# A change to a kernel

A Trainium2 kernel in Tile for eight cores. Each change is traced through the code before it is run; then its result is given, and at the end why.

## The inputs

From the reference program:

~~~python
kernel_name = 'mk_vit_tower_cls_d1_tok_img768_r4_ffe6b0'
~~~

The reference program's inputs, by name, type and shape, before any split over the cores:

~~~text
x: bfloat16 [8, 3, 128, 128]
cls_tok: bfloat16 [1, 1, 192]
L0_tok_W: bfloat16 [768, 192]
L0_tok_b: bfloat16 [192]
L0_tok_positions: bfloat16 [1, 192, 14, 14]
L0_tok_cls_embedding: bfloat16 [1, 1, 192]
L0_attn_Wqr: bfloat16 [192, 192]
L0_attn_Wqi: bfloat16 [192, 192]
L0_attn_Wkr: bfloat16 [192, 192]
L0_attn_Wki: bfloat16 [192, 192]
L0_attn_Wv: bfloat16 [192, 192]
L0_ffn_attn_q: bfloat16 [4, 192, 768]
L0_ffn_attn_k: bfloat16 [4, 192, 768]
L0_ffn_attn_v: bfloat16 [4, 192, 768]
L0_ffn_attn_o: bfloat16 [4, 768, 192]
L0_ffn_ffn_wi: bfloat16 [4, 192, 768]
L0_ffn_ffn_wo: bfloat16 [4, 768, 192]
L0_ffn_ln1: bfloat16 [4, 192]
L0_ffn_ln2: bfloat16 [4, 192]
L0_ffn_ln_f: bfloat16 [192]
L0_ffn_rel_emb: bfloat16 [32, 12]
L0_ffn_gate_w: bfloat16 [2, 192, 8]
L0_ffn_moe_w1: bfloat16 [2, 8, 192, 768]
L0_ffn_moe_w2: bfloat16 [2, 8, 768, 192]
~~~

## The kernel

This version passes the check below.

~~~python
import ml_dtypes
import numpy as np
import concourse.bass as bass
from concourse import mybir
BF = mybir.dt.bfloat16
F32 = mybir.dt.float32
AF = mybir.ActivationFunctionType
OP = mybir.AluOpType
AX = mybir.AxisListType
ET = mybir.EngineType
N = 66
D = 192
H = 12
L = 4
E = 8
FF = 768
NEG_BUCKETS = [0, 1, 2, 3, 4, 5, 6, 7, 8, 8, 8, 8, 9, 9, 9, 9, 10, 10, 10, 10, 10, 10, 10] + [11] * 9 + [12] * 14 + [13] * 18 + [14] * 2
POS_BUCKETS = [0] + [b + 16 for b in NEG_BUCKETS[1:]]
def input_shard_spec():
    return {"x": (("core_a", "core_b", "hbm"), None, None, None)}
def _consts():
    oh = np.zeros((32, 262), np.float32)
    for i in range(131):
        d = i - 65
        b = POS_BUCKETS[d] if d >= 0 else NEG_BUCKETS[-d]
        oh[b, i] = 1.0
        oh[b, 131 + 130 - i] = 1.0
    c = np.zeros((128, 268), np.float32)
    c[:, 0:128] = np.eye(128)
    for j in range(N):
        c[j, 128 + N - 1 - j] = 1.0
    c[0, 194] = 1.0
    c[1, 195] = 1.0
    c[2, 196 : 194 + N] = 1.0
    c[0:N, 260:268] = np.arange(8)
    return c.astype(ml_dtypes.bfloat16), oh.astype(ml_dtypes.bfloat16)
def kernel(tc, ins, outs):
    nc = tc.nc
    out = outs[0]
    cst_np, oh_np = _consts()
    cst_d = nc.inline_tensor(cst_np, name="cst")
    oh_d = nc.inline_tensor(oh_np, name="oh")
    idf_d = nc.inline_tensor(np.eye(96, dtype=np.float32), name="idf")
    scr = nc.dram_tensor("bias_scr", [12, 262], BF)
    with (
        tc.tile_pool(name="w", bufs=1) as wp,
        tc.tile_pool(name="lw", bufs=3) as lwp,
        tc.tile_pool(name="mw", bufs=8) as mwp,
        tc.tile_pool(name="sb", bufs=2) as sp,
        tc.tile_pool(name="ph", bufs=1, space=bass.MemoryType.PSUM) as php,
        tc.tile_pool(name="pw", bufs=1, space=bass.MemoryType.PSUM) as pwp,
        tc.tile_pool(name="pa", bufs=6, space=bass.MemoryType.PSUM) as pap,
    ):
        with tc.manual_schedule(engines={ET.PE, ET.Activation, ET.DVE, ET.Pool, ET.SP}):
            mine = _body(tc, nc, ins, scr, cst_d, oh_d, idf_d, wp, lwp, mwp, sp, php, pwp, pap)
        every = mwp.tile([33, 8, 2 * D], BF, name="every", tag="w1")
        with tc.collective(replica_groups=[list(range(8))], shared_outs=[every[:]], sems=1) as cc:
            (recv,) = cc.sems
            inc = cc.remote_dma_broadcast_einops(every[:], mine[:], remote_sem=recv, repeat="R p f -> S p R f")
            cc.wait_inc(recv, inc, acquire=[every[:]])
        nc.sync.dma_start(out=out[:, :, :].rearrange("r (p s) f -> p r (s f)", s=2), in_=every[:])
def _body(tc, nc, ins, scr, cst_d, oh_d, idf_d, wp, lwp, mwp, sp, php, pwp, pap):
    V, S, G, T = nc.vector, nc.scalar, nc.gpsimd, nc.tensor
    def ps(shape, dt=F32):
        return pap.tile(shape, dt, name="pa", tag="pa")
    def wt(shape, name, dt=BF):
        return wp.tile(shape, dt, name=name)
    def st(shape, name, dt=F32):
        return sp.tile(shape, dt, name=name, tag=name)
    def mm(o, lhsT, rhs, start=False, stop=True):
        T.matmul(o, lhsT, rhs, start=start, stop=stop, skip_group_check=True)
    x2 = wt([96, 1032], "x2")
    xin = ins["x"]
    def load_x(r, c, eng):
        eng.dma_start(
            out=x2[r * 48 + c * 16 : r * 48 + (c + 1) * 16, 8 - 8 * r : 1032 - 8 * r].rearrange("p (a w) -> p a w", a=8),
            in_=xin[0, c, :, :].rearrange("(a i) w -> i a w", i=16),
        )
    wtok = wt([96, 8, D], "wtok")
    wtv = ins["L0_tok_W"][:, :].rearrange("(p r j) d -> r p j d", j=8, r=2)
    cst = wt([128, 268], "cst_sb")
    posf = wt([96, 2, 14, 14], "posf")
    rows = wt([3, D], "rows")
    relb = wt([32, H], "relb")
    oh = wt([32, 262], "oh_sb")
    lnr = wt([9, D], "lnr")
    idf = wt([96, 96], "idf_sb", F32)
    for c in range(3):
        load_x(0, c, nc.sync)
    for c in range(3):
        load_x(1, c, nc.scalar)
    nc.sync.dma_start(out=wtok[0:48], in_=wtv[0])
    nc.scalar.dma_start(out=wtok[48:96], in_=wtv[1])
    nc.sync.dma_start(out=cst[:], in_=cst_d[:])
    nc.scalar.dma_start(out=posf[:], in_=ins["L0_tok_positions"][0].rearrange("(c p) a b -> p c a b", p=96))
    aw = {}
    for i, nm in enumerate(("Wqr", "Wqi", "Wkr", "Wki", "Wv")):
        aw[nm] = wt([96, 2, D], "aw" + nm)
        (nc.sync, nc.scalar)[i == 1].dma_start(out=aw[nm][:], in_=ins["L0_attn_" + nm][:, :].rearrange("(c p) d -> p c d", p=96))
    S.preload_act_table_set("natural_log_exp_and_others")
    G.dma_start(out=rows[0:1, :], in_=ins["cls_tok"][0, :, :])
    G.dma_start(out=rows[1:2, :], in_=ins["L0_tok_cls_embedding"][0, :, :])
    G.dma_start(out=rows[2:3, :], in_=ins["L0_tok_b"][:].unsqueeze(0))
    G.dma_start(out=relb[:], in_=ins["L0_ffn_rel_emb"][:, :])
    G.dma_start(out=oh[:], in_=oh_d[:])
    G.dma_start(out=lnr[0:4, :], in_=ins["L0_ffn_ln1"][:, :])
    G.dma_start(out=lnr[4:8, :], in_=ins["L0_ffn_ln2"][:, :])
    G.dma_start(out=lnr[8:9, :], in_=ins["L0_ffn_ln_f"][:].unsqueeze(0))
    G.dma_start(out=idf[:], in_=idf_d[:])
    gw = {}
    for m in range(2):
        gw[2 * m + 1] = wt([96, 2, E], f"gw{m}")
        G.dma_start(out=gw[2 * m + 1][:], in_=ins["L0_ffn_gate_w"][m].rearrange("(c p) e -> p c e", p=96))
    wq, wk, wv, wo, wi, wf = [], [], [], [], [], []
    w1, w2 = {}, {}
    for l in range(L):
        for lst, nm, key in ((wq, "wq", "attn_q"), (wk, "wk", "attn_k"), (wv, "wv", "attn_v")):
            t = lwp.tile([96, 2, FF], BF, name=f"{nm}{l}", tag=nm)
            nc.sync.dma_start(out=t[:], in_=ins["L0_ffn_" + key][l].rearrange("(c p) f -> p c f", p=96))
            lst.append(t)
        t = lwp.tile([128, 6, D], BF, name=f"wo{l}", tag="wo")
        nc.sync.dma_start(out=t[:], in_=ins["L0_ffn_attn_o"][l].rearrange("(t p) d -> p t d", p=128))
        wo.append(t)
        t = lwp.tile([96, 2, FF], BF, name=f"wi{l}", tag="wi")
        nc.sync.dma_start(out=t[:], in_=ins["L0_ffn_ffn_wi"][l].rearrange("(c p) f -> p c f", p=96))
        wi.append(t)
        t = lwp.tile([128, 3, 2 * D], BF, name=f"wf{l}", tag="wf")
        nc.sync.dma_start(out=t[:], in_=ins["L0_ffn_ffn_wo"][l].rearrange("(t p s) d -> p t (s d)", p=128, s=2))
        wf.append(t)
        if l in (1, 3):
            m = l // 2
            w1[l], w2[l] = [], []
            for e in range(0, E, 2):
                a = mwp.tile([96, 2, 2, FF], BF, name=f"w1_{m}_{e}", tag="w1")
                b = mwp.tile([128, 2, 3, 2 * D], BF, name=f"w2_{m}_{e}", tag="w2")
                nc.sync.dma_start(out=a[:], in_=ins["L0_ffn_moe_w1"][m, e : e + 2].rearrange("e (c p) f -> p e c f", p=96))
                nc.sync.dma_start(out=b[:], in_=ins["L0_ffn_moe_w2"][m, e : e + 2].rearrange("e (t p s) d -> p e t (s d)", p=128, s=2))
                w1[l] += [a[:, 0], a[:, 1]]
                w2[l] += [b[:, 0], b[:, 1]]
    ident = cst[:, 0:128]
    i66 = cst[0:N, 0:N]
    i96 = cst[0:96, 0:96]
    anti = cst[0:N, 128 : 128 + N]
    sel = cst[0:3, 194 : 194 + N]
    ones = wt([96, 128], "ones")
    V.memset(ones[:], 1.0)
    epst = {}
    for e_ in (1e-5, 1e-6, 1e-11):
        t = wt([128, 1], f"eps{len(epst)}", F32)
        V.memset(t[:], e_)
        epst[e_] = t
    kbd4 = wt([128, 3, 4, N], "kbd4")
    V.memset(kbd4[:], 0.0)
    vm = wt([N, 2, 672], "vm")
    V.memset(vm[:], 0.0)
    ob = wt([N, 672], "ob")
    G.memset(ob[:], 0.0)
    G.memset(ob[:].rearrange("p (i w) -> p i w", w=112)[:, :, 0:16], 1.0)
    kbd, vbd = [], []
    for i in range(2):
        kbd.append(wt([128, 6, 2, N], f"kbd{i}"))
        vbd.append(wt([N, 6, 2, 128], f"vbd{i}"))
    G.memset(kbd[0][:], 0.0)
    G.memset(vbd[0][:], 0.0)
    e01 = wt([N, 2, 128], "e01")
    G.memset(e01[:], 0.0)
    G.memset(e01[:, 0, 0:64], 1.0)
    G.memset(e01[:, 1, 64:128], 1.0)
    posc = wt([96, 2, 14, 8], "posc")
    posr = wt([96, 2, 8, 8], "posr")
    pcv = posc[:].rearrange("p c a (b g) -> p (c a) b g", g=4)
    pfv = posf[:].rearrange("p c a (b g) -> p (c a) b g", g=7)
    V.tensor_copy(out=pcv[:, :, :, 0:1], in_=pfv[:, :, :, 0:1])
    V.tensor_copy(out=pcv[:, :, :, 1:4], in_=pfv[:, :, :, 1:6:2])
    psrc = posc[:].rearrange("p c (b a) g -> p (c b) a g", a=7)
    pdst = posr[:].rearrange("p c (b a) g -> p (c b) a g", a=4)
    V.tensor_copy(out=pdst[:, :, 0:1, :], in_=psrc[:, :, 0:1, :])
    V.tensor_copy(out=pdst[:, :, 1:4, :], in_=psrc[:, :, 1:6:2, :])
    hT0 = php.tile([96, 2, N], F32, name="hT", tag="hT")
    for j in range(8):
        for c in range(2):
            mm(hT0[:, c, 2:N], wtok[:, j, c * 96 : (c + 1) * 96], x2[:, 8 + j : 8 + j + 1009 : 16], start=(j == 0 and c == 0))
    for c in range(2):
        mm(hT0[:, c, 2:N], i96, posr[:, c].rearrange("p a b -> p (a b)"))
    for c in range(2):
        mm(hT0[:, c, :], rows[:, c * 96 : (c + 1) * 96], sel)
    wQ1 = wt([96, 2, H, 32], "wQ1")
    wQ2 = wt([96, 2, H, 32], "wQ2")
    wK1 = wt([96, 2, H, 32], "wK1")
    wVT = wt([96, 2, D], "wVT")
    def transp(nm):
        tp = ps([96, 2, D], BF)
        for c in range(2):
            for o in range(2):
                T.transpose(tp[:, c, o * 96 : (o + 1) * 96], aw[nm][:, o, c * 96 : (c + 1) * 96], i96)
        return tp, tp[:].rearrange("p c (h d) -> p c h d", d=16)
    def chain(ssum, parts, eps, scale, nm, cols=N):
        lg = st([parts, cols], "lg" + nm)
        S.activation(lg[:], ssum, AF.Ln, bias=epst[eps][0:parts, :], scale=scale)
        rs = st([parts, cols], "rs" + nm)
        S.activation(rs[:], lg[:], AF.Exp, scale=-0.5)
        return rs
    def mean_sub(hb, raw, dt, nm):
        ms = ps([96, N])
        for c in range(2):
            mm(ms[:], ones[:, 0:96], hb[:, c, :], start=(c == 0))
        hc = st([96, 2, N], "hc" + nm, dt)
        V.scalar_tensor_tensor(hc[:], ms[:].unsqueeze(1).to_broadcast([96, 2, N]), -1.0 / D, raw[:], op0=OP.mult, op1=OP.add)
        return hc
    def sumsq(sq):
        ss = ps([128, N])
        for c in range(2):
            mm(ss[:], ones[:], sq[:, c, :], start=(c == 0))
        return ss
    raw0 = sp.tile([96, 2, N], F32, name="raw0", tag="raw0", bufs=1)
    S.copy(raw0[:], hT0[:])
    hb = st([96, 2, N], "hb", BF)
    V.tensor_copy(out=hb[:], in_=hT0[:])
    tp, tpv = transp("Wqr")
    V.tensor_copy(out=wQ1[:, :, :, 0:16], in_=tpv)
    S.mul(wQ2[:, :, :, 16:32], tpv, -1.0)
    hcb = mean_sub(hb, raw0, BF, "a")
    sq = st([96, 2, N], "sq", BF)
    S.activation(sq[:], hcb[:], AF.Square)
    tp, tpv = transp("Wqi")
    V.tensor_copy(out=wQ1[:, :, :, 16:32], in_=tpv)
    S.copy(wQ2[:, :, :, 0:16], tpv)
    ss = ps([128, N])
    for c in range(2):
        mm(ss[:], ones[:], sq[:, c, :], start=(c == 0))
    ssc = ps([N, 1])
    for c in range(2):
        mm(ssc[:], sq[:, c, :], ones[:, 0:1], start=(c == 0))
    tpk, tpkv = transp("Wkr")
    V.tensor_copy(out=wK1[:, :, :, 0:16], in_=tpkv)
    rs = chain(ss[:], 128, 1e-5, 1.0 / D, "")
    rsc = chain(ssc[:], N, 1e-5, 1.0 / D, "c", 1)
    tpk, tpkv = transp("Wki")
    V.tensor_copy(out=wK1[:, :, :, 16:32], in_=tpkv)
    def proj(w, t, c):
        return w[:, c].rearrange("p h d -> p (h d)")[:, t * 128 : (t + 1) * 128]
    k1p = ps([128, 3, N])
    for t in range(3):
        for c in range(2):
            mm(k1p[:, t, :], proj(wK1, t, c), hcb[:, c, :], start=(t == 0 and c == 0))
    for i in range(4):
        sl = slice(i * 32, (i + 1) * 32)
        V.tensor_tensor(kbd4[sl, :, i, :], k1p[sl, :, :], rs[sl, :].unsqueeze(1).to_broadcast([32, 3, N]), op=OP.mult)
    q12p = ps([128, 6, N])
    for i, w in enumerate((wQ1, wQ2)):
        for t in range(3):
            for c in range(2):
                mm(q12p[:, i * 3 + t, :], proj(w, t, c), hcb[:, c, :], start=(i == 0 and t == 0 and c == 0))
    q12 = wt([128, 6, N], "q12")
    S.copy(q12[:], q12p[:])
    tp, _ = transp("Wv")
    S.copy(wVT[:], tp[:])
    lnw_f = wt([96, 2, 9], "lnw_f", F32)
    biasR = wt([N, H, N], "biasR")
    biasT = wt([N, H, N], "biasT")
    srp, sip, zt, szt = [], [], [], []
    parts = (((0, 0, 4), (1, 0, 2)), ((1, 2, 4), (2, 0, 4)))
    for g in range(2):
        pr = []
        for o in (0, 3):
            p_ = ps([N, 6, N])
            col = 0
            for t, a, b in parts[g]:
                mm(p_[:, col : col + b - a, :], q12[:, o + t, :], kbd4[:, t, a:b, :], start=(col == 0))
                col += b - a
            pr.append(p_)
        s1 = st([N, 6, N], "s1")
        S.activation(s1[:], pr[0][:], AF.Square, scale=rsc[:])
        s2 = st([N, 6, N], "s2")
        S.activation(s2[:], pr[1][:], AF.Square, scale=rsc[:])
        z = s1
        V.scalar_tensor_tensor(z[:].rearrange("p a b -> p (a b)"), s1[:].rearrange("p a b -> p (a b)"), 1.6e-17, s2[:].rearrange("p a b -> p (a b)"), op0=OP.max, op1=OP.add)
        zt.append((s1, s2))
        if g == 0:
            v0p = ps([N, D])
            for c in range(2):
                mm(v0p[:], hcb[:, c, :], wVT[:, c, :], start=(c == 0))
            for c in range(2):
                V.tensor_scalar_mul(
                    vm[:, c, :].rearrange("p (i w) -> p i w", w=112)[:, :, 0:16],
                    v0p[:, c * 96 : (c + 1) * 96].rearrange("p (i d) -> p i d", d=16),
                    rsc[:],
                )
    sds = []
    for g in range(2):
        sc, lz = zt[g]
        S.activation(lz[:], sc[:], AF.Ln, scale=0.0625)
        S.activation(sc[:], lz[:], AF.Exp, scale=0.5)
        mx = st([N, 6], "mx")
        V.tensor_reduce(mx[:], sc[:], axis=AX.X, op=OP.max)
        sd = st([N, 6, N], "sd", BF)
        V.tensor_tensor(sd[:], sc[:], mx[:].unsqueeze(2).to_broadcast([N, 6, N]), op=OP.subtract)
        sds.append(sd)
    tb_ps = ps([12, 262])
    T.matmul(tb_ps[:], relb[:], oh[:], start=True, stop=True)
    tb = wt([12, 262], "tb")
    V.tensor_copy(out=tb[:], in_=tb_ps[:])
    G.dma_start(out=scr[:, :], in_=tb[:])
    scr_t = scr[:, :].tensor
    G.dma_start(out=biasR[:], in_=bass.AP(scr_t, 0, [[1, N], [262, H], [1, N]]))
    G.dma_start(out=biasT[:], in_=bass.AP(scr_t, 131, [[1, N], [262, H], [1, N]]))
    G.memset(kbd[1][:], 0.0)
    G.memset(vbd[1][:], 0.0)
    lnp = ps([96, 2, 10], BF)
    for c in range(2):
        T.transpose(lnp[:, c, 0:9], lnr[:, c * 96 : (c + 1) * 96], ident[0:9, 0:9])
    V.tensor_copy(out=lnw_f[:], in_=lnp[:, :, 0:9])
    iota8 = wt([N, 8], "iota8", F32)
    V.tensor_copy(out=iota8[:], in_=cst[0:N, 260:268])
    h1 = wt([96, 2, N], "h1", F32)
    hb = st([96, 2, N], "hb", BF)
    for g in range(2):
        tq = ps([N, 6, N], BF)
        for j in range(6):
            T.transpose(tq[:, j, :], sds[g][:, j, :], i66)
        pt = st([N, 6, N], "pt", BF)
        S.activation(pt[:], tq[:], AF.Exp)
        sm = ps([96, N])
        for j in range(6):
            mm(sm[:], ob[:, j * 96 : (j + 1) * 96], pt[:, j, :], start=(j == 0))
        cx = ps([96, N])
        for j in range(6):
            mm(cx[:], vm[:, g, j * 96 : (j + 1) * 96], pt[:, j, :], start=(j == 0))
        lg = st([96, N], "lg0")
        S.activation(lg[:], sm[:], AF.Ln)
        rc = st([96, N], "rc0")
        S.activation(rc[:], lg[:], AF.Exp, scale=-1.0)
        cn = st([96, N], "cn0")
        V.tensor_tensor(cn[:], cx[:], rc[:], op=OP.mult)
        V.tensor_tensor(h1[:, g, :], cn[:], raw0[:, g, :], op=OP.add)
        V.tensor_copy(out=hb[:, g, :], in_=h1[:, g, :])
    hc = mean_sub(hb, h1, F32, "b")
    hT = php.tile([96, 2, N], F32, name="hT", tag="hT")
    hres = wt([96, 2, N], "hres", F32)
    def lnb(col):
        return lnw_f[:, :, col : col + 1].to_broadcast([96, 2, N])
    def bc(rs, n, parts=128):
        return rs[0:parts, :].unsqueeze(1).to_broadcast([parts, n, N])
    def up(w, nx, t, pst, n_, start):
        for c in range(2):
            mm(pst[:, n_, :], w[:, c, t * 128 : (t + 1) * 128], nx[:, c, :], start=(start and c == 0))
    def upf(w, nx, t, pst, n_, start):
        o = (t // 2) * 256 + t % 2
        for c in range(2):
            mm(pst[:, n_, :], w[:, c, o : o + 255 : 2], nx[:, c, :], start=(start and c == 0))
    def down(w, act, t, n_):
        for c in range(2):
            mm(hT[:, c, :], w[:, t, c * 96 : (c + 1) * 96], act[:, n_, :])
    def downf(w, act, t, n_):
        for c in range(2):
            o = (t % 2) * D + c * 96
            mm(hT[:, c, :], w[:, t // 2, o : o + 96], act[:, n_, :])
    for l in range(L):
        src = hc if l == 0 else hT
        kb, vb = kbd[l % 2], vbd[l % 2]
        hw = st([96, 2, N], "hw", BF)
        V.tensor_tensor(hw[:], src[:], lnb(l), op=OP.mult)
        sq = st([96, 2, N], "sq", BF)
        S.activation(sq[:], src[:], AF.Square)
        ss = ps([128, N])
        qp = ps([128, 6, N])
        kp = ps([128, 6, N])
        for t in range(3):
            up(wq[l], hw, t, qp, t, t == 0)
        for c in range(2):
            mm(ss[:], ones[:], sq[:, c, :], start=(c == 0))
        if l == 0:
            rs = chain(ss[:], 128, 1e-11, (1.0 + 1e-6) / D, "")
            rln = chain(ss[0:96, :], 96, 1e-5, 1.0 / D, "n")
        else:
            rs = chain(ss[:], 128, 1e-6, 1.0 / D, "")
        nx = st([96, 2, N], "nx", BF)
        G.tensor_tensor(nx[:], hw[:], bc(rs, 2, 96), op=OP.mult)
        if l == 0:
            G.tensor_tensor(hres[:], hc[:], bc(rln, 2, 96), op=OP.mult)
        for t in range(3):
            up(wk[l], hw, t, kp, t, t == 0)
        for t in range(3, 6):
            up(wq[l], hw, t, qp, t, False)
        for t in range(3, 6):
            up(wk[l], hw, t, kp, t, False)
        q = st([128, 6, N], "q", BF)
        for g in range(2):
            gs = slice(3 * g, 3 * g + 3)
            V.tensor_tensor(q[:, gs, :], qp[:, gs, :], bc(rs, 3), op=OP.mult)
            for hh in range(2):
                hs = slice(hh * 64, (hh + 1) * 64)
                V.tensor_tensor(kb[hs, gs, hh, :], kp[hs, gs, :], rs[hs, :].unsqueeze(1).to_broadcast([64, 3, N]), op=OP.mult)
        vps = [ps([N, 3, 2, 64]) for _ in range(2)]
        sps = [ps([N, 6, N])]
        mm(sps[0][:], anti, biasR[:, 0:6, :], start=True)
        def vproj(f):
            for c in range(2):
                mm(vps[f][:], nx[:, c, :], wv[l][:, c, f * 384 : (f + 1) * 384], start=(c == 0))
            S.copy(vb[:, f * 3 : (f + 1) * 3, 0, 0:64], vps[f][:, :, 0, :])
            S.copy(vb[:, f * 3 : (f + 1) * 3, 1, 64:128], vps[f][:, :, 1, :])
        vproj(0)
        for j in range(3):
            mm(sps[0][:, 2 * j : 2 * j + 2, :], q[:, j, :], kb[:, j])
        sps.append(ps([N, 6, N]))
        mm(sps[1][:], anti, biasR[:, 6:12, :], start=True)
        for j in range(3):
            mm(sps[1][:, 2 * j : 2 * j + 2, :], q[:, 3 + j, :], kb[:, 3 + j])
        ngs = []
        for g in range(2):
            ng = st([N, 6], "ng", BF)
            V.tensor_reduce(ng[:], sps[g][:], axis=AX.X, op=OP.max, negate=True)
            ngs.append(ng)
        stp = []
        for g in range(2):
            s_ = ps([N, 6, N])
            mm(s_[:], anti, biasT[:, g * 6 : (g + 1) * 6, :], start=True)
            for j in range(6):
                h = g * 6 + j
                mm(s_[:, j, :], kb[:, h // 2, h % 2, :], q[:, h // 2, :])
            stp.append(s_)
            if g == 0:
                vproj(1)
                for j in range(6):
                    mm(s_[:, j, :], ngs[0][:, j : j + 1].to_broadcast([N, N]), i66)
        for j in range(6):
            mm(stp[1][:, j, :], ngs[1][:, j : j + 1].to_broadcast([N, N]), i66)
        if l == 0:
            T.matmul(hT[:], idf[:], hres[:], start=True, stop=True, skip_group_check=True)
        pts = []
        for g in range(2):
            pt = st([N, 6, N], "pt", BF)
            S.activation(pt[:], stp[g][:], AF.Exp)
            pts.append(pt)
        cxs, css = [], []
        for g in range(2):
            pt = pts[g]
            sm = ps([128, 3, N])
            ptv = pt[:].rearrange("p (t a) q -> p t a q", a=2)
            for a in range(2):
                mm(sm[:], e01[:, a, :], ptv[:, :, a, :], start=(a == 0))
            cx = ps([128, 3, N])
            for j in range(6):
                h = g * 6 + j
                mm(cx[:, j // 2, :], vb[:, h // 2, h % 2, :], pt[:, j, :], start=(j == 0))
            lg = st([128, 3, N], "lg2")
            S.activation(lg[:], sm[:], AF.Ln)
            rc = st([128, 3, N], "rc2")
            S.activation(rc[:], lg[:], AF.Exp, scale=-1.0)
            cs = st([128, 3, N], "cs", BF)
            V.tensor_tensor(cs[:], cx[:], rc[:], op=OP.mult)
            css.append(cs)
        for g in range(2):
            for j in range(3):
                down(wo[l], css[g], g * 3 + j, j)
        moe = l in (1, 3)
        sq = st([96, 2, N], "sq", BF)
        S.activation(sq[:], hT[:], AF.Square)
        ha = st([128, 6, N], "ha", BF)
        if not moe:
            hw = st([96, 2, N], "hw", BF)
            V.tensor_tensor(hw[:], hT[:], lnb(4 + l), op=OP.mult)
            ss = ps([128, N])
            hps = [ps([128, 3, N]) for _ in range(2)]
            for t in range(3):
                upf(wi[l], hw, t, hps[0], t, t == 0)
            for c in range(2):
                mm(ss[:], ones[:], sq[:, c, :], start=(c == 0))
            rs = chain(ss[:], 128, 1e-6, 1.0 / D, "")
            for t in range(3):
                upf(wi[l], hw, 3 + t, hps[1], t, t == 0)
            for g in range(2):
                V.scalar_tensor_tensor(ha[:, 3 * g : 3 * g + 3, :], hps[g][:], 0.0, bc(rs, 3), op0=OP.max, op1=OP.mult)
            for t in range(6):
                downf(wf[l], ha, t, t)
            continue
        ss = ps([128, N])
        for c in range(2):
            mm(ss[:], ones[:], sq[:, c, :], start=(c == 0))
        rs = chain(ss[:], 128, 1e-6, 1.0 / D, "")
        S.preload_act_table_set("gelu_and_others")
        nx = st([96, 2, N], "nx", BF)
        for c in range(2):
            V.scalar_tensor_tensor(nx[:, c, :], hT[:, c, :], lnw_f[:, c, 4 + l : 5 + l], rs[0:96, :], op0=OP.mult, op1=OP.mult)
        gp = ps([N, E])
        for c in range(2):
            mm(gp[:], nx[:, c, :], gw[l][:, c, :], start=(c == 0))
        t8 = st([N, 8], "t8")
        V.max(t8[:], gp[:])
        ix = st([N, 8], "ix", mybir.dt.uint32)
        V.max_index(ix[:], t8[:], gp[:])
        hps = [ps([128, 3, N]) for _ in range(2)]
        for g in range(2):
            for t in range(3):
                upf(wi[l], nx, 3 * g + t, hps[g], t, t == 0)
        dl = st([N, 1], "dl")
        V.tensor_tensor(dl[:], t8[:, 0:1], t8[:, 1:2], op=OP.subtract)
        ixf = st([N, 2], "ixf")
        G.tensor_copy(out=ixf[:], in_=ix[:, 0:2])
        th = st([N, 1], "th")
        S.activation(th[:], dl[:], AF.Tanh, scale=0.5)
        V.tensor_scalar_max(ha[:, 0:3, :], hps[0][:], 0.0)
        g2 = st([N, 2], "g2")
        V.tensor_scalar(g2[:, 0:1], th[:], 0.5, 0.5, op0=OP.mult, op1=OP.add)
        V.tensor_scalar(g2[:, 1:2], th[:], -0.5, 0.5, op0=OP.mult, op1=OP.add)
        ca = st([N, E], "ca")
        V.tensor_scalar(ca[:], iota8[:], ixf[:, 0:1], g2[:, 0:1], op0=OP.is_equal, op1=OP.mult)
        cb = st([N, E], "cb")
        V.tensor_scalar(cb[:], iota8[:], ixf[:, 1:2], g2[:, 1:2], op0=OP.is_equal, op1=OP.mult)
        cw = st([N, E], "cw", BF)
        V.tensor_tensor(cw[:], ca[:], cb[:], op=OP.add)
        V.tensor_scalar_max(ha[:, 3:6, :], hps[1][:], 0.0)
        cwb = sp.tile([128, E, N], BF, name="cwb", tag="cwb", bufs=1)
        hes, ges = {}, {}
        def w1e(e):
            hp = ps([128, 6, N])
            for t in range(6):
                upf(w1[l][e], nx, t, hp, t, t == 0)
            ge = sp.tile([128, 6, N], BF, name="ge", tag="ge", bufs=4)
            S.activation(ge[:], hp[:], AF.Gelu)
            ges[e] = ge
        def w2e(e):
            gg = sp.tile([128, 6, N], BF, name="gg", tag="gg", bufs=3)
            V.tensor_tensor(gg[:], ges[e][:], cwb[:, e, :].unsqueeze(1).to_broadcast([128, 6, N]), op=OP.mult)
            for t in range(6):
                downf(w2[l][e], gg, t, t)
        w1e(0)
        w1e(1)
        for t in range(6):
            downf(wf[l], ha, t, t)
        for f in range(2):
            cp = ps([128, 4, N])
            for e in range(4):
                mm(cp[:, e, :], cw[:, f * 4 + e : f * 4 + e + 1].to_broadcast([N, 128]), i66, start=(e == 0))
            V.tensor_copy(out=cwb[:, f * 4 : f * 4 + 4, :], in_=cp[:])
        w1e(2)
        for e in range(E):
            w2e(e)
            if e + 3 < E:
                w1e(e + 3)
            if e + 3 == E - 1:
                S.preload_act_table_set("natural_log_exp_and_others")
    sq = st([96, 2, N], "sq", BF)
    S.activation(sq[:], hT[:], AF.Square)
    ss = sumsq(sq)
    fo = sp.tile([96, 2, N], F32, name="fo", tag="fo", bufs=1)
    V.tensor_tensor(fo[:], hT[:], lnb(8), op=OP.mult)
    rs = chain(ss[:], 128, 1e-6, 1.0 / D, "")
    f2 = sp.tile([96, 2, N], F32, name="f2", tag="f2", bufs=1)
    V.tensor_tensor(f2[:], fo[:], bc(rs, 2, 96), op=OP.mult)
    fb = st([96, 2, N], "fb", BF)
    V.tensor_tensor(fb[:], f2[:], h1[:], op=OP.add)
    ot = ps([33, 2, D], BF)
    for s_ in range(2):
        for c in range(2):
            T.transpose(ot[:, s_, c * 96 : (c + 1) * 96], fb[:, c, s_ : N : 2], i96)
    mine = wt([33, 2 * D], "mine")
    V.tensor_copy(out=mine[:], in_=ot[:].rearrange("p a d -> p (a d)"))
    return mine
~~~

## The check

Each version is built for the chip and then run in the instruction-level simulator with its race detector on. The run must end, and the outputs must be finite and agree with the reference within bounds. A version can fail by a data race, a semaphore race, a deadlock, NaN or inf, wrong values, a read of memory that it has not written, or a refusal by the build. The simulator fills memory that was never written with NaN and refuses most reads of bytes that still belong to an earlier tile. Tile gives a tile its slot at its first write; tiles of one tag take their slots in the order in which the code first writes them, while other ready work may be reordered; a deadlock over slots is found when the kernel is built.

## Change 1, to the kernel above

~~~diff
--- before.py
+++ after.py
@@ -69,14 +69,15 @@
         return sp.tile(shape, dt, name=name, tag=name)
     def mm(o, lhsT, rhs, start=False, stop=True):
         T.matmul(o, lhsT, rhs, start=start, stop=stop, skip_group_check=True)
-    x2 = wt([96, 1032], "x2")
+    x2 = lwp.tile([96, 2, FF], BF, name="x2", tag="wv")[:].rearrange("p a b -> p (a b)")
     xin = ins["x"]
     def load_x(r, c, eng):
         eng.dma_start(
             out=x2[r * 48 + c * 16 : r * 48 + (c + 1) * 16, 8 - 8 * r : 1032 - 8 * r].rearrange("p (a w) -> p a w", a=8),
             in_=xin[0, c, :, :].rearrange("(a i) w -> i a w", i=16),
         )
-    wtok = wt([96, 8, D], "wtok")
+    wtok_t = wt([96, 8 * D + 32], "wtok")
+    wtok = wtok_t[:, 0 : 8 * D].rearrange("p (j d) -> p j d", d=D)
     wtv = ins["L0_tok_W"][:, :].rearrange("(p r j) d -> r p j d", j=8, r=2)
     cst = wt([128, 268], "cst_sb")
     posf = wt([96, 2, 14, 14], "posf")
@@ -85,24 +86,30 @@
     oh = wt([32, 262], "oh_sb")
     lnr = wt([9, D], "lnr")
     idf = wt([96, 96], "idf_sb", F32)
-    for c in range(3):
-        load_x(0, c, nc.sync)
-    for c in range(3):
-        load_x(1, c, nc.scalar)
+    aw = {nm: wt([96, 2, D], "aw" + nm) for nm in ("Wqr", "Wqi", "Wkr", "Wki", "Wv")}
+    def load_aw(nm, eng):
+        eng.dma_start(out=aw[nm][:], in_=ins["L0_attn_" + nm][:, :].rearrange("(c p) d -> p c d", p=96))
+    load_x(0, 0, nc.sync)
+    load_x(1, 0, nc.scalar)
+    load_x(0, 2, G)
+    load_x(0, 1, nc.sync)
+    load_x(1, 1, nc.scalar)
+    load_x(1, 2, G)
     nc.sync.dma_start(out=wtok[0:48], in_=wtv[0])
     nc.scalar.dma_start(out=wtok[48:96], in_=wtv[1])
     nc.sync.dma_start(out=cst[:], in_=cst_d[:])
     nc.scalar.dma_start(out=posf[:], in_=ins["L0_tok_positions"][0].rearrange("(c p) a b -> p c a b", p=96))
-    aw = {}
-    for i, nm in enumerate(("Wqr", "Wqi", "Wkr", "Wki", "Wv")):
-        aw[nm] = wt([96, 2, D], "aw" + nm)
-        (nc.sync, nc.scalar)[i == 1].dma_start(out=aw[nm][:], in_=ins["L0_attn_" + nm][:, :].rearrange("(c p) d -> p c d", p=96))
+    load_aw("Wkr", nc.sync)
+    load_aw("Wqr", nc.scalar)
+    load_aw("Wki", nc.sync)
+    load_aw("Wqi", nc.sync)
+    load_aw("Wv", nc.sync)
     S.preload_act_table_set("natural_log_exp_and_others")
+    G.dma_start(out=relb[:], in_=ins["L0_ffn_rel_emb"][:, :])
+    G.dma_start(out=oh[:], in_=oh_d[:])
     G.dma_start(out=rows[0:1, :], in_=ins["cls_tok"][0, :, :])
     G.dma_start(out=rows[1:2, :], in_=ins["L0_tok_cls_embedding"][0, :, :])
     G.dma_start(out=rows[2:3, :], in_=ins["L0_tok_b"][:].unsqueeze(0))
-    G.dma_start(out=relb[:], in_=ins["L0_ffn_rel_emb"][:, :])
-    G.dma_start(out=oh[:], in_=oh_d[:])
     G.dma_start(out=lnr[0:4, :], in_=ins["L0_ffn_ln1"][:, :])
     G.dma_start(out=lnr[4:8, :], in_=ins["L0_ffn_ln2"][:, :])
     G.dma_start(out=lnr[8:9, :], in_=ins["L0_ffn_ln_f"][:].unsqueeze(0))
@@ -113,37 +120,53 @@
         G.dma_start(out=gw[2 * m + 1][:], in_=ins["L0_ffn_gate_w"][m].rearrange("(c p) e -> p c e", p=96))
     wq, wk, wv, wo, wi, wf = [], [], [], [], [], []
     w1, w2 = {}, {}
-    for l in range(L):
+    biasR = wt([N, H, N], "biasR")
+    biasT = wt([N, H, N], "biasT")
+    tb = wt([12, 262], "tb")
+    def padded(pool, name, tag, n):
+        t = pool.tile([128, n + 32], BF, name=name, tag=tag)
+        G.memset(t[:, n : n + 32], 0.0)
+        return t
+    def load_layer(l):
         for lst, nm, key in ((wq, "wq", "attn_q"), (wk, "wk", "attn_k"), (wv, "wv", "attn_v")):
             t = lwp.tile([96, 2, FF], BF, name=f"{nm}{l}", tag=nm)
             nc.sync.dma_start(out=t[:], in_=ins["L0_ffn_" + key][l].rearrange("(c p) f -> p c f", p=96))
             lst.append(t)
-        t = lwp.tile([128, 6, D], BF, name=f"wo{l}", tag="wo")
-        nc.sync.dma_start(out=t[:], in_=ins["L0_ffn_attn_o"][l].rearrange("(t p) d -> p t d", p=128))
+        t = padded(lwp, f"wo{l}", "wo", 6 * D)
+        nc.sync.dma_start(out=t[:, 0 : 6 * D].rearrange("p (t d) -> p t d", d=D), in_=ins["L0_ffn_attn_o"][l].rearrange("(t p) d -> p t d", p=128))
         wo.append(t)
+        if l == 0:
+            scr_t = scr[:, :].tensor
+            nc.sync.dma_start(out=biasR[:], in_=bass.AP(scr_t, 0, [[1, N], [262, H], [1, N]]))
+            nc.sync.dma_start(out=biasT[:], in_=bass.AP(scr_t, 131, [[1, N], [262, H], [1, N]]))
         t = lwp.tile([96, 2, FF], BF, name=f"wi{l}", tag="wi")
         nc.sync.dma_start(out=t[:], in_=ins["L0_ffn_ffn_wi"][l].rearrange("(c p) f -> p c f", p=96))
         wi.append(t)
-        t = lwp.tile([128, 3, 2 * D], BF, name=f"wf{l}", tag="wf")
-        nc.sync.dma_start(out=t[:], in_=ins["L0_ffn_ffn_wo"][l].rearrange("(t p s) d -> p t (s d)", p=128, s=2))
+        t = padded(lwp, f"wf{l}", "wf", 6 * D)
+        nc.sync.dma_start(out=t[:, 0 : 6 * D].rearrange("p (t x) -> p t x", t=3), in_=ins["L0_ffn_ffn_wo"][l].rearrange("(t p s) d -> p t (s d)", p=128, s=2))
         wf.append(t)
-        if l in (1, 3):
-            m = l // 2
-            w1[l], w2[l] = [], []
-            for e in range(0, E, 2):
-                a = mwp.tile([96, 2, 2, FF], BF, name=f"w1_{m}_{e}", tag="w1")
-                b = mwp.tile([128, 2, 3, 2 * D], BF, name=f"w2_{m}_{e}", tag="w2")
-                nc.sync.dma_start(out=a[:], in_=ins["L0_ffn_moe_w1"][m, e : e + 2].rearrange("e (c p) f -> p e c f", p=96))
-                nc.sync.dma_start(out=b[:], in_=ins["L0_ffn_moe_w2"][m, e : e + 2].rearrange("e (t p s) d -> p e t (s d)", p=128, s=2))
-                w1[l] += [a[:, 0], a[:, 1]]
-                w2[l] += [b[:, 0], b[:, 1]]
+    def load_moe(l):
+        m = l // 2
+        w1[l], w2[l] = [], []
+        for e in range(0, E, 2):
+            a = mwp.tile([96, 2, 2, FF], BF, name=f"w1_{m}_{e}", tag="w1")
+            b = padded(mwp, f"w2_{m}_{e}", "w2", 12 * D)
+            nc.sync.dma_start(out=a[:], in_=ins["L0_ffn_moe_w1"][m, e : e + 2].rearrange("e (c p) f -> p e c f", p=96))
+            nc.sync.dma_start(out=b[:, 0 : 12 * D].rearrange("p (e t x) -> p e t x", e=2, t=3), in_=ins["L0_ffn_moe_w2"][m, e : e + 2].rearrange("e (t p s) d -> p e t (s d)", p=128, s=2))
+            w1[l] += [a[:, 0], a[:, 1]]
+            w2[l] += [b[:, 0 : 6 * D + 32], b[:, 6 * D : 12 * D + 32]]
     ident = cst[:, 0:128]
     i66 = cst[0:N, 0:N]
     i96 = cst[0:96, 0:96]
     anti = cst[0:N, 128 : 128 + N]
     sel = cst[0:3, 194 : 194 + N]
-    ones = wt([96, 128], "ones")
-    V.memset(ones[:], 1.0)
+    ones_t = wt([128, 512], "ones")
+    V.memset(ones_t[:], 1.0)
+    ones = ones_t[0:96, 0:128]
+    wrm = pwp.tile([128, 512], F32, name="wrm")
+    def warm(n):
+        for _ in range(n):
+            T.matmul(wrm[:], ones_t[:, 0:128], ones_t[:], start=True, stop=True)
     epst = {}
     for e_ in (1e-5, 1e-6, 1e-11):
         t = wt([128, 1], f"eps{len(epst)}", F32)
@@ -153,6 +176,7 @@
     V.memset(kbd4[:], 0.0)
     vm = wt([N, 2, 672], "vm")
     V.memset(vm[:], 0.0)
+    V.memset(wtok_t[:, 8 * D :], 0.0)
     ob = wt([N, 672], "ob")
     G.memset(ob[:], 0.0)
     G.memset(ob[:].rearrange("p (i w) -> p i w", w=112)[:, :, 0:16], 1.0)
@@ -160,8 +184,8 @@
     for i in range(2):
         kbd.append(wt([128, 6, 2, N], f"kbd{i}"))
         vbd.append(wt([N, 6, 2, 128], f"vbd{i}"))
-    G.memset(kbd[0][:], 0.0)
-    G.memset(vbd[0][:], 0.0)
+        G.memset(kbd[i][:], 0.0)
+        G.memset(vbd[i][:], 0.0)
     e01 = wt([N, 2, 128], "e01")
     G.memset(e01[:], 0.0)
     G.memset(e01[:, 0, 0:64], 1.0)
@@ -176,10 +200,12 @@
     pdst = posr[:].rearrange("p c (b a) g -> p (c b) a g", a=4)
     V.tensor_copy(out=pdst[:, :, 0:1, :], in_=psrc[:, :, 0:1, :])
     V.tensor_copy(out=pdst[:, :, 1:4, :], in_=psrc[:, :, 1:6:2, :])
-    hT0 = php.tile([96, 2, N], F32, name="hT", tag="hT")
+    hT0_t = php.tile([128, 2, N], F32, name="hT", tag="hT")
+    hT0 = hT0_t[0:96]
+    warm(7)
     for j in range(8):
         for c in range(2):
-            mm(hT0[:, c, 2:N], wtok[:, j, c * 96 : (c + 1) * 96], x2[:, 8 + j : 8 + j + 1009 : 16], start=(j == 0 and c == 0))
+            mm(hT0_t[:, c, 2:N], wtok_t[:, j * D + c * 96 : j * D + c * 96 + 128], x2[:, 8 + j : 8 + j + 1009 : 16], start=(j == 0 and c == 0))
     for c in range(2):
         mm(hT0[:, c, 2:N], i96, posr[:, c].rearrange("p a b -> p (a b)"))
     for c in range(2):
@@ -201,42 +227,52 @@
         S.activation(rs[:], lg[:], AF.Exp, scale=-0.5)
         return rs
     def mean_sub(hb, raw, dt, nm):
-        ms = ps([96, N])
-        for c in range(2):
-            mm(ms[:], ones[:, 0:96], hb[:, c, :], start=(c == 0))
+        ms = ps([128, N])
+        for c in range(2):
+            mm(ms[:], ones, hb[:, c, :], start=(c == 0))
         hc = st([96, 2, N], "hc" + nm, dt)
-        V.scalar_tensor_tensor(hc[:], ms[:].unsqueeze(1).to_broadcast([96, 2, N]), -1.0 / D, raw[:], op0=OP.mult, op1=OP.add)
+        V.scalar_tensor_tensor(hc[:], ms[0:96, :].unsqueeze(1).to_broadcast([96, 2, N]), -1.0 / D, raw[:], op0=OP.mult, op1=OP.add)
         return hc
     def sumsq(sq):
         ss = ps([128, N])
         for c in range(2):
-            mm(ss[:], ones[:], sq[:, c, :], start=(c == 0))
+            mm(ss[:], ones, sq[:, c, :], start=(c == 0))
         return ss
+    tb_ps = ps([12, 262])
+    T.matmul(tb_ps[:], relb[:], oh[:], start=True, stop=True)
     raw0 = sp.tile([96, 2, N], F32, name="raw0", tag="raw0", bufs=1)
-    S.copy(raw0[:], hT0[:])
     hb = st([96, 2, N], "hb", BF)
-    V.tensor_copy(out=hb[:], in_=hT0[:])
+    V.tensor_copy(out=hb[:], in_=hT0)
+    S.copy(raw0[:], hT0)
+    tp, tpv = transp("Wkr")
+    hcb = mean_sub(hb, raw0, BF, "a")
+    V.tensor_copy(out=wK1[:, :, :, 0:16], in_=tpv)
+    sq = st([96, 2, N], "sq", BF)
+    S.activation(sq[:], hcb[:], AF.Square)
+    tp, tpv = transp("Wki")
+    V.tensor_copy(out=wK1[:, :, :, 16:32], in_=tpv)
+    V.tensor_copy(out=tb[:], in_=tb_ps[:])
+    nc.sync.dma_start(out=scr[:, :], in_=tb[:])
+    load_layer(0)
+    load_layer(1)
+    load_moe(1)
+    load_layer(2)
+    load_layer(3)
+    load_moe(3)
+    ss = ps([128, N])
+    for c in range(2):
+        mm(ss[:], ones, sq[:, c, :], start=(c == 0))
+    ssc = ps([N, 1])
+    for c in range(2):
+        mm(ssc[:], sq[:, c, :], ones[:, 0:1], start=(c == 0))
     tp, tpv = transp("Wqr")
     V.tensor_copy(out=wQ1[:, :, :, 0:16], in_=tpv)
+    rs = chain(ss[:], 128, 1e-5, 1.0 / D, "")
     S.mul(wQ2[:, :, :, 16:32], tpv, -1.0)
-    hcb = mean_sub(hb, raw0, BF, "a")
-    sq = st([96, 2, N], "sq", BF)
-    S.activation(sq[:], hcb[:], AF.Square)
     tp, tpv = transp("Wqi")
     V.tensor_copy(out=wQ1[:, :, :, 16:32], in_=tpv)
     S.copy(wQ2[:, :, :, 0:16], tpv)
-    ss = ps([128, N])
-    for c in range(2):
-        mm(ss[:], ones[:], sq[:, c, :], start=(c == 0))
-    ssc = ps([N, 1])
-    for c in range(2):
-        mm(ssc[:], sq[:, c, :], ones[:, 0:1], start=(c == 0))
-    tpk, tpkv = transp("Wkr")
-    V.tensor_copy(out=wK1[:, :, :, 0:16], in_=tpkv)
-    rs = chain(ss[:], 128, 1e-5, 1.0 / D, "")
     rsc = chain(ssc[:], N, 1e-5, 1.0 / D, "c", 1)
-    tpk, tpkv = transp("Wki")
-    V.tensor_copy(out=wK1[:, :, :, 16:32], in_=tpkv)
     def proj(w, t, c):
         return w[:, c].rearrange("p h d -> p (h d)")[:, t * 128 : (t + 1) * 128]
     k1p = ps([128, 3, N])
@@ -256,8 +292,6 @@
     tp, _ = transp("Wv")
     S.copy(wVT[:], tp[:])
     lnw_f = wt([96, 2, 9], "lnw_f", F32)
-    biasR = wt([N, H, N], "biasR")
-    biasT = wt([N, H, N], "biasT")
     srp, sip, zt, szt = [], [], [], []
     parts = (((0, 0, 4), (1, 0, 2)), ((1, 2, 4), (2, 0, 4)))
     for g in range(2):
@@ -296,16 +330,6 @@
         sd = st([N, 6, N], "sd", BF)
         V.tensor_tensor(sd[:], sc[:], mx[:].unsqueeze(2).to_broadcast([N, 6, N]), op=OP.subtract)
         sds.append(sd)
-    tb_ps = ps([12, 262])
-    T.matmul(tb_ps[:], relb[:], oh[:], start=True, stop=True)
-    tb = wt([12, 262], "tb")
-    V.tensor_copy(out=tb[:], in_=tb_ps[:])
-    G.dma_start(out=scr[:, :], in_=tb[:])
-    scr_t = scr[:, :].tensor
-    G.dma_start(out=biasR[:], in_=bass.AP(scr_t, 0, [[1, N], [262, H], [1, N]]))
-    G.dma_start(out=biasT[:], in_=bass.AP(scr_t, 131, [[1, N], [262, H], [1, N]]))
-    G.memset(kbd[1][:], 0.0)
-    G.memset(vbd[1][:], 0.0)
     lnp = ps([96, 2, 10], BF)
     for c in range(2):
         T.transpose(lnp[:, c, 0:9], lnr[:, c * 96 : (c + 1) * 96], ident[0:9, 0:9])
@@ -314,28 +338,33 @@
     V.tensor_copy(out=iota8[:], in_=cst[0:N, 260:268])
     h1 = wt([96, 2, N], "h1", F32)
     hb = st([96, 2, N], "hb", BF)
+    tqs = []
     for g in range(2):
         tq = ps([N, 6, N], BF)
         for j in range(6):
             T.transpose(tq[:, j, :], sds[g][:, j, :], i66)
+        tqs.append(tq)
+    for g in range(2):
+        tq = tqs[g]
         pt = st([N, 6, N], "pt", BF)
         S.activation(pt[:], tq[:], AF.Exp)
-        sm = ps([96, N])
+        sm = ps([128, N])
         for j in range(6):
-            mm(sm[:], ob[:, j * 96 : (j + 1) * 96], pt[:, j, :], start=(j == 0))
-        cx = ps([96, N])
+            mm(sm[:], ob[:, j * 96 : j * 96 + 128], pt[:, j, :], start=(j == 0))
+        cx = ps([128, N])
         for j in range(6):
-            mm(cx[:], vm[:, g, j * 96 : (j + 1) * 96], pt[:, j, :], start=(j == 0))
+            mm(cx[:], vm[:, g, j * 96 : j * 96 + 128], pt[:, j, :], start=(j == 0))
         lg = st([96, N], "lg0")
-        S.activation(lg[:], sm[:], AF.Ln)
+        S.activation(lg[:], sm[0:96, :], AF.Ln)
         rc = st([96, N], "rc0")
         S.activation(rc[:], lg[:], AF.Exp, scale=-1.0)
         cn = st([96, N], "cn0")
-        V.tensor_tensor(cn[:], cx[:], rc[:], op=OP.mult)
+        V.tensor_tensor(cn[:], cx[0:96, :], rc[:], op=OP.mult)
+        V.tensor_tensor(hb[:, g, :], cn[:], raw0[:, g, :], op=OP.add)
         V.tensor_tensor(h1[:, g, :], cn[:], raw0[:, g, :], op=OP.add)
-        V.tensor_copy(out=hb[:, g, :], in_=h1[:, g, :])
     hc = mean_sub(hb, h1, F32, "b")
-    hT = php.tile([96, 2, N], F32, name="hT", tag="hT")
+    hT_t = php.tile([128, 2, N], F32, name="hT", tag="hT")
+    hT = hT_t[0:96]
     hres = wt([96, 2, N], "hres", F32)
     def lnb(col):
         return lnw_f[:, :, col : col + 1].to_broadcast([96, 2, N])
@@ -350,25 +379,29 @@
             mm(pst[:, n_, :], w[:, c, o : o + 255 : 2], nx[:, c, :], start=(start and c == 0))
     def down(w, act, t, n_):
         for c in range(2):
-            mm(hT[:, c, :], w[:, t, c * 96 : (c + 1) * 96], act[:, n_, :])
+            mm(hT_t[:, c, :], w[:, t * D + c * 96 : t * D + c * 96 + 128], act[:, n_, :])
     def downf(w, act, t, n_):
         for c in range(2):
-            o = (t % 2) * D + c * 96
-            mm(hT[:, c, :], w[:, t // 2, o : o + 96], act[:, n_, :])
+            o = t * D + c * 96
+            mm(hT_t[:, c, :], w[:, o : o + 128], act[:, n_, :])
     for l in range(L):
-        src = hc if l == 0 else hT
+        src = hc[:] if l == 0 else hT
         kb, vb = kbd[l % 2], vbd[l % 2]
+        sq = st([96, 2, N], "sq", BF)
+        S.activation(sq[:], src, AF.Square)
         hw = st([96, 2, N], "hw", BF)
-        V.tensor_tensor(hw[:], src[:], lnb(l), op=OP.mult)
-        sq = st([96, 2, N], "sq", BF)
-        S.activation(sq[:], src[:], AF.Square)
+        V.tensor_tensor(hw[:], src, lnb(l), op=OP.mult)
         ss = ps([128, N])
-        qp = ps([128, 6, N])
-        kp = ps([128, 6, N])
+        qk = [ps([128, 2, 3, N]) for _ in range(2)]
+        warm(2)
+        for c in range(2):
+            mm(ss[:], ones, sq[:, c, :], start=(c == 0))
         for t in range(3):
-            up(wq[l], hw, t, qp, t, t == 0)
-        for c in range(2):
-            mm(ss[:], ones[:], sq[:, c, :], start=(c == 0))
+            up(wq[l], hw, t, qk[0][:, 0], t, t == 0)
+        for t in range(3):
+            up(wk[l], hw, t, qk[0][:, 1], t, False)
+        for t in range(3):
+            up(wq[l], hw, 3 + t, qk[1][:, 0], t, t == 0)
         if l == 0:
             rs = chain(ss[:], 128, 1e-11, (1.0 + 1e-6) / D, "")
             rln = chain(ss[0:96, :], 96, 1e-5, 1.0 / D, "n")
@@ -378,30 +411,30 @@
         G.tensor_tensor(nx[:], hw[:], bc(rs, 2, 96), op=OP.mult)
         if l == 0:
             G.tensor_tensor(hres[:], hc[:], bc(rln, 2, 96), op=OP.mult)
-        for t in range(3):
-            up(wk[l], hw, t, kp, t, t == 0)
-        for t in range(3, 6):
-            up(wq[l], hw, t, qp, t, False)
-        for t in range(3, 6):
-            up(wk[l], hw, t, kp, t, False)
         q = st([128, 6, N], "q", BF)
-        for g in range(2):
-            gs = slice(3 * g, 3 * g + 3)
-            V.tensor_tensor(q[:, gs, :], qp[:, gs, :], bc(rs, 3), op=OP.mult)
-            for hh in range(2):
-                hs = slice(hh * 64, (hh + 1) * 64)
-                V.tensor_tensor(kb[hs, gs, hh, :], kp[hs, gs, :], rs[hs, :].unsqueeze(1).to_broadcast([64, 3, N]), op=OP.mult)
+        V.tensor_tensor(q[:, 0:3, :], qk[0][:, 0], bc(rs, 3), op=OP.mult)
+        for hh in range(2):
+            hs = slice(hh * 64, (hh + 1) * 64)
+            V.tensor_tensor(kb[hs, 0:3, hh, :], qk[0][hs, 1], rs[hs, :].unsqueeze(1).to_broadcast([64, 3, N]), op=OP.mult)
+        V.tensor_tensor(q[:, 3:6, :], qk[1][:, 0], bc(rs, 3), op=OP.mult)
+        kp1 = ps([128, 3, N])
         vps = [ps([N, 3, 2, 64]) for _ in range(2)]
         sps = [ps([N, 6, N])]
+        warm(1)
         mm(sps[0][:], anti, biasR[:, 0:6, :], start=True)
+        for t in range(3):
+            up(wk[l], nx, 3 + t, kp1, t, t == 0)
+        for hh in range(2):
+            hs = slice(hh * 64, (hh + 1) * 64)
+            S.copy(kb[hs, 3:6, hh, :], kp1[hs])
         def vproj(f):
             for c in range(2):
                 mm(vps[f][:], nx[:, c, :], wv[l][:, c, f * 384 : (f + 1) * 384], start=(c == 0))
             S.copy(vb[:, f * 3 : (f + 1) * 3, 0, 0:64], vps[f][:, :, 0, :])
             S.copy(vb[:, f * 3 : (f + 1) * 3, 1, 64:128], vps[f][:, :, 1, :])
-        vproj(0)
         for j in range(3):
             mm(sps[0][:, 2 * j : 2 * j + 2, :], q[:, j, :], kb[:, j])
+        vproj(0)
         sps.append(ps([N, 6, N]))
         mm(sps[1][:], anti, biasR[:, 6:12, :], start=True)
         for j in range(3):
@@ -420,13 +453,13 @@
                 mm(s_[:, j, :], kb[:, h // 2, h % 2, :], q[:, h // 2, :])
             stp.append(s_)
             if g == 0:
-                vproj(1)
                 for j in range(6):
                     mm(s_[:, j, :], ngs[0][:, j : j + 1].to_broadcast([N, N]), i66)
+        vproj(1)
         for j in range(6):
             mm(stp[1][:, j, :], ngs[1][:, j : j + 1].to_broadcast([N, N]), i66)
         if l == 0:
-            T.matmul(hT[:], idf[:], hres[:], start=True, stop=True, skip_group_check=True)
+            T.matmul(hT, idf[:], hres[:], start=True, stop=True, skip_group_check=True)
         pts = []
         for g in range(2):
             pt = st([N, 6, N], "pt", BF)
@@ -455,28 +488,30 @@
                 down(wo[l], css[g], g * 3 + j, j)
         moe = l in (1, 3)
         sq = st([96, 2, N], "sq", BF)
-        S.activation(sq[:], hT[:], AF.Square)
+        S.activation(sq[:], hT, AF.Square)
         ha = st([128, 6, N], "ha", BF)
         if not moe:
             hw = st([96, 2, N], "hw", BF)
-            V.tensor_tensor(hw[:], hT[:], lnb(4 + l), op=OP.mult)
+            V.tensor_tensor(hw[:], hT, lnb(4 + l), op=OP.mult)
             ss = ps([128, N])
             hps = [ps([128, 3, N]) for _ in range(2)]
+            warm(2)
+            for c in range(2):
+                mm(ss[:], ones, sq[:, c, :], start=(c == 0))
             for t in range(3):
                 upf(wi[l], hw, t, hps[0], t, t == 0)
-            for c in range(2):
-                mm(ss[:], ones[:], sq[:, c, :], start=(c == 0))
             rs = chain(ss[:], 128, 1e-6, 1.0 / D, "")
             for t in range(3):
                 upf(wi[l], hw, 3 + t, hps[1], t, t == 0)
             for g in range(2):
                 V.scalar_tensor_tensor(ha[:, 3 * g : 3 * g + 3, :], hps[g][:], 0.0, bc(rs, 3), op0=OP.max, op1=OP.mult)
+            warm(2)
             for t in range(6):
                 downf(wf[l], ha, t, t)
             continue
         ss = ps([128, N])
         for c in range(2):
-            mm(ss[:], ones[:], sq[:, c, :], start=(c == 0))
+            mm(ss[:], ones, sq[:, c, :], start=(c == 0))
         rs = chain(ss[:], 128, 1e-6, 1.0 / D, "")
         S.preload_act_table_set("gelu_and_others")
         nx = st([96, 2, N], "nx", BF)
@@ -541,10 +576,10 @@
             if e + 3 == E - 1:
                 S.preload_act_table_set("natural_log_exp_and_others")
     sq = st([96, 2, N], "sq", BF)
-    S.activation(sq[:], hT[:], AF.Square)
+    S.activation(sq[:], hT, AF.Square)
     ss = sumsq(sq)
     fo = sp.tile([96, 2, N], F32, name="fo", tag="fo", bufs=1)
-    V.tensor_tensor(fo[:], hT[:], lnb(8), op=OP.mult)
+    V.tensor_tensor(fo[:], hT, lnb(8), op=OP.mult)
     rs = chain(ss[:], 128, 1e-6, 1.0 / D, "")
     f2 = sp.tile([96, 2, N], F32, name="f2", tag="f2", bufs=1)
     V.tensor_tensor(f2[:], fo[:], bc(rs, 2, 96), op=OP.mult)
~~~

### Trace

**Step 1, inventory in diff order.**
- x2 moves from pool `wp` to `lwp`, tag `wv`, viewed as [96, 1536]. wtok gains a 32-column pad (`wtok_t`).
- The x loads spread over sync, scalar and G. The `aw` loads are reordered.
- Loads move into `load_layer` and `load_moe`. `padded` tiles (tags wo, wf, w2) get `G.memset` on columns n..n+31. scr, biasR and biasT DMAs move to sync.
- ones becomes [128, 512]. `wrm` takes the bank of pool `pw`, and `warm(n)` writes it.
- kbd[1] and vbd[1] memsets move earlier. `hT0_t` and `hT_t` span 128 partitions.
- mean_sub, sm and cx widen to 128 rows. tb_ps and the tb copy move up, and the six load calls follow them.
- Layer 0..3: `qk` pairs and `kp1` replace qp and kp. S.copy fills kb for t 3..5. vproj calls move.
- down and downf use flat columns, 128 wide.

**Step 2, x2 in tag wv.** There are three slots. First writes come in the order x2, wv0, wv1, wv2, wv3. wv2 waits for the last j=7 matmul on x2, and wv3 waits for layer 0's vproj. Read columns are 8+j to 1016+j, at most 1023. Partitions 0..47 are written at 8..1031 and partitions 48..95 at 0..1023, so every column read is written. SP carries only DMAs here, so the wait for x2 holds back nothing that x2's readers need: wtok, cst and the `aw` loads are issued earlier.

**Step 3, wide slices.** For wtok, j=7, c=1 gives 1344+96+128 = 1568 = 8·192+32, the exact width; `V.memset(wtok_t[:, 8 * D :], 0.0)` writes the pad. For downf, t=5, c=1 gives 960+96+128 = 1184 = 6·192+32. The w2 second half covers columns 1152..2335 of 2336. ob and vm end at 480+128 = 608, under 672. All are in range and written, provided the pad memsets run.

**Step 4, PSUM space and tag pa.** The banks are 1 + 1 + 6 = 8. wrm is 512·4 = 2048 B, one bank. qk is 2·3·66·4 = 1584 B. In a layer the first writes go ss, qk0, qk1, sps0, kp1, vps0, which fills six slots. sps1 takes ss's slot after the chain reads it, stp0 and stp1 take the qk slots after the DVE products, and vps1 takes a slot that earlier DVE or ACT work has released. Each release comes from work placed earlier on DVE or ACT, so no cycle appears here. At the start, tb_ps, Wkr, ms, Wki, ss and ssc fill six. Wqr then needs a slot that one of them releases, and the DVE reads of ms, Wkr and Wki and the tb copy stand before it in the code.

**Step 5, kp1 numerics.** Before: kb = (wk·hw)·rs. Now t 3..5 use nx = hw·rs, then a plain copy. The value is the same up to bf16 rounding. q for 3..5 still has its rs factor through `qk[1][:, 0]`. Starts: qk0 has one start for both halves, and the k half passes False on other columns of the bank, so cleared bits make it overwrite. That closes correctly.

**Step 6, bias path.** scr is written on SP after the tb copy. biasR and biasT are read on SP inside `load_layer(0)`. The DVE tb copy depends on PE and on relb and oh from G, none of which needs a later SP load. The write of scr and the reads after it, on one queue, are not ordered by issue, but the DRAM dependency is Tile's to wait on, and the semaphores are not printed.

**Step 7, Pool queue and padded tiles.** Question: can the pad memsets block Pool? `with tc.manual_schedule(engines={ET.PE, ET.Activation, ET.DVE, ET.Pool, ET.SP})` covers Pool, and the placement of preloads and loads in this code relies on written order.
Tag `wo` lives in `lwp`, bufs=3:
- load_layer(0): wo0's first write is `G.memset(t[:, n : n + 32], 0.0)`, slot 0.
- load_layer(1): wo1, slot 1.
- load_moe(1): w2 tiles 1..4 of 8 slots.
- load_layer(2): wo2, slot 2.
- load_layer(3): wo3 needs a fourth slot, so its memset waits for the release of wo0.

wo0's last reader is `down(wo[l], css[g], g * 3 + j, j)` in layer 0, on PE. That needs css, hence cx, hence vb, filled from `mm(vps[f][:], nx[:, c, :], wv[l]...)`. nx is written by `G.tensor_tensor(nx[:], hw[:], bc(rs, 2, 96), op=OP.mult)`, which is on Pool and written after all six load calls. kp1 needs nx as well.

**Step 8, closing the loop.** Pool: memset wo3 → wo0 released → PE down, layer 0 → vproj and kp1 → nx → Pool instruction behind memset wo3. It is a cycle. Before the change, these tiles' first writes were `nc.sync.dma_start`, so only SP waited, and SP owed layer 0 nothing. wf3 repeats the pattern against wf0. w2 does not: eight tiles over eight slots. The one escape would be Pool issuing nx ahead of the memset, which the manual order excludes as far as its name and use show; its implementation is not printed.

**Step 9, quadrant 3 of hT.** The layer 0 `T.matmul(hT, idf[:], hres[:], start=True...)` has M=96, so per the Trainium skill's PSUM page the written bits are cleared only in the quadrants it writes. down then accumulates into partitions 96..127 over what hT0_t left. Every reader takes `hT_t[0:96]`, so values are safe. Whether the simulator objects to the add over an earlier tile's bytes is open, and it would come at run time.

**Step 10, remaining spots.** `hb[:, g, :]` directly from cn + raw0 rounds as before. warm writes wrm from written ones, and nothing reads wrm. SBUF growth is small: 64 B per padded tile and 768 B for ones, against 2064 B freed. G's DMA of x has the same dtype as on sync.

**Step 11, weighing.** The Pool cycle of steps 7 and 8 is independent of timing under written order, and slot deadlocks are found at build, before any simulated access. The quadrant 3 remark is second and uncertain. Forecast: the build should report a deadlock over the fourth `wo` tile.

Verdict before the run: it deadlocks (chance of passing: 8 in 100).

### Result

The version deadlocked.

~~~text
concourse.bass_interp.DeadlockException: Deadlock detected!
Tile wo3_327 (needed by I-328, InstMemset from kernel.py::128) is waiting for a slot of tag 'wo' of pool 'lw' (bufs=3); all of that tag's slots are held by wo0_263, wo1_279, wo2_313.
Tile wk3_323 (needed by I-324, InstDMACopy from kernel.py::133) is waiting for a slot of tag 'wk' of pool 'lw' (bufs=3); all of that tag's slots are held by wk0_259, wk1_275, wk2_309.
If the tiles on a line above must be live at the same time, raise bufs= for their tag or give some of them another tag.
Core 0, ins I-326, InstDMACopy from kernel.py::133 deadlocked waiting for instruction I-324, InstDMACopy from kernel.py::133 to start in instruction I-326
Core 0, ins I-329, InstDMACopy from kernel.py::136 deadlocked waiting for instruction I-326, InstDMACopy from kernel.py::133 to start in instruction I-329
Core 0, ins I-331, InstDMACopy from kernel.py::143 deadlocked waiting for instruction I-329, InstDMACopy from kernel.py::136 to start in instruction I-331
Core 0, ins I-333, InstMemset from kernel.py::128 deadlocked waiting for instruction I-328, InstMemset from kernel.py::128 to start in instruction I-333
Core 0, ins I-334, InstDMACopy from kernel.py::146 deadlocked waiting for instruction I-331, InstDMACopy from kernel.py::143 to start in instruction I-334
Core 0, ins I-337, InstMemset from kernel.py::128 deadlocked waiting for instruction I-333, InstMemset from kernel.py::128 to start in instruction I-337
Core 0, ins I-338, InstDMACopy from kernel.py::154 deadlocked waiting for instruction I-334, InstDMACopy from kernel.py::146 to start in instruction I-338
Core 0, ins I-339, InstDMACopy from kernel.py::155 deadlocked waiting for instruction I-338, InstDMACopy from kernel.py::154 to start in instruction I-339
Core 0, ins I-343, InstDMACopy from kernel.py::154 deadlocked waiting for instruction I-339, InstDMACopy from kernels/tile_own_29e2f2b
~~~

## Trying a fix

Steps 7 and 8 found it: wo3_327 at I-328, `G.memset`, lacks a slot of `wo` (bufs=3), and I-333 and I-337 queue behind it. wk3_323 delays only SP. With `bufs=3` the fourth-layer `wo` and `wf` memsets must follow layer 0's `nx` on Pool; moving both calls retains SP's order and needs no extra SBUF.

~~~diff
--- before.py
+++ after.py
@@ -258,6 +258,4 @@
     load_moe(1)
     load_layer(2)
-    load_layer(3)
-    load_moe(3)
     ss = ps([128, N])
     for c in range(2):
@@ -386,4 +384,7 @@
             mm(hT_t[:, c, :], w[:, o : o + 128], act[:, n_, :])
     for l in range(L):
+        if l == 1:
+            load_layer(3)
+            load_moe(3)
         src = hc[:] if l == 0 else hT
         kb, vb = kbd[l % 2], vbd[l % 2]
~~~

At the head of layer 1, Pool has already issued layer 0's `nx`, and the last PE reads of wo0 and wf0 are written earlier, so both memsets get slots without a cycle. The eight w2 tiles still fit eight slots, and no space is added. The risk is a fault that the deadlock hid: layer 0's 96-row start leaves quadrant 3 of `hT_t` to accumulate on an earlier tile's bytes. That is the main reason for doubt. Chance of passing: 69 in 100.

The patched version read memory that it had not written, or went out of bounds.

~~~text
concourse.bass_interp.WorkerFailure: Worker process crashed during simulation: 1 (exit code 1), 2 (exit code 1), 3 (exit code 1), 4 (exit code 1), 5 (exit code 1), 6 (exit code 1), 7 (exit code 1), 8 (exit code 1)
Worker 1 raised RuntimeError: Attempt to read data for psum tensor hT_496 (id: 27) accessed memory that's potentially conflicting with
- hT_198 (line 203, id: 2)
(The other workers' errors are in this exception's `raised`, and on stderr.)
~~~

### A second try, on top of the first

The run shows that the first fault is gone and another one that it hid now shows. All eight workers failed; Worker 1's printed error is a read for PSUM tensor hT_496 conflicting with hT_198, from line 203. Both share the one slot of `hT`. The 128-wide `hT0_t` matmuls set written bits in quadrant 3. In layer 0, `T.matmul(hT, idf[:], hres[:], start=True...)` has 96 output rows, so it clears and writes quadrants 0 to 2 only. The first `down` then names 128 rows without a start and adds onto the earlier tile's bytes. The widened `hT_t` together with the 96-row start set this off. A repair must start all 128 rows. A 96 by 128 `idf`, zero in its last 32 columns, does so and retains the wide weight slices.

~~~diff
--- before.py
+++ after.py
@@ -41,5 +41,5 @@
     cst_d = nc.inline_tensor(cst_np, name="cst")
     oh_d = nc.inline_tensor(oh_np, name="oh")
-    idf_d = nc.inline_tensor(np.eye(96, dtype=np.float32), name="idf")
+    idf_d = nc.inline_tensor(np.eye(96, 128, dtype=np.float32), name="idf")
     scr = nc.dram_tensor("bias_scr", [12, 262], BF)
     with (
@@ -86,5 +86,5 @@
     oh = wt([32, 262], "oh_sb")
     lnr = wt([9, D], "lnr")
-    idf = wt([96, 96], "idf_sb", F32)
+    idf = wt([96, 128], "idf_sb", F32)
     aw = {nm: wt([96, 2, D], "aw" + nm) for nm in ("Wqr", "Wqi", "Wkr", "Wki", "Wv")}
     def load_aw(nm, eng):
@@ -461,5 +461,5 @@
             mm(stp[1][:, j, :], ngs[1][:, j : j + 1].to_broadcast([N, N]), i66)
         if l == 0:
-            T.matmul(hT, idf[:], hres[:], start=True, stop=True, skip_group_check=True)
+            T.matmul(hT_t[:], idf[:], hres[:], start=True, stop=True, skip_group_check=True)
         pts = []
         for g in range(2):
~~~

The start matmul now writes every row and column that `down` and `downf` later add to, with zeros in rows 96 to 127, so no byte of hT_198 is read. Rows 0 to 95 are unchanged. The other widened groups, `hT0_t`, `sm`, `cx` and the mean, already start at 128 rows. The cost is 128 B per partition for `idf`. What remains is a later race or a value error that the crash hid. Chance of passing: 85 in 100.

The patched version passed the check.

The run confirms both repairs together, the first try's run already being free of the deadlock; the patched version was not run on a chip. The patch cures the fault and keeps the padding and wide slices, giving up the early placement of the fourth layer's memsets and loads. "A repair must start all 128 rows" is too strong: a 96-column `down` and `downf` would also avoid the read, at the cost of the wide slices.

## Why change 1 failed

The rule comes from the manual order together with the build's message: a first write that waits for a slot must not precede, on its engine, work which that slot's release needs. Before the change `nc.sync.dma_start` made these first writes, so only SP waited.

The second rule comes from the Trainium skill's PSUM page and the second run: a start clears written bits only in the quadrants that it writes, so, unless a VectorE memset to 0.0 comes first, a group must not add in a quadrant that no start of its own covers where an earlier tile left the bits set, since there it reads the earlier tile. Before the change `hT` and its `down` matmuls had 96 rows, in three quadrants throughout. Rows 96 to 127 of `hT_t` are never read by a later engine, so that fault could not change the outputs, and the refusal was the simulator's. The second try therefore removes a real read of stale bytes but changes no output.

On a chip. The build stops while the instructions are being ordered, so no program exists and nothing reaches a chip.

The trace in hindsight. Steps 7 and 8 decided the first result, and their counts hold. Step 8 left open whether Pool could issue nx ahead of the memset; the build settles that it could not. The steps named the `wo` cycle and its `wf` repeat, while the wait over `wk` follows from the need for nx that step 7 noted for kp1. Step 9 decided the second: it left open whether the simulator objects to the add over an earlier tile's bytes, and the run of the first try shows that it does.

To carry over. When a padding memset becomes a rotating tile's first write on a manually ordered compute engine, count the tag's slots and check that everything the oldest tile's release needs on that engine is written before the memset of the tile that exceeds `bufs`. When a matmul group is widened, check that its starts cover every quadrant that the later matmuls add to.
